# A change to a kernel

A Trainium2 kernel in raw Bass. Each change is traced through the code before it is run; then its result is given, and at the end why.

## The inputs

The reference program's inputs, by name, type and shape:

~~~text
L0_attn_a_hidden_states: float32 [2, 1024, 256]
L0_attn_a_Wq: float32 [256, 256]
L0_attn_a_bq: float32 [256]
L0_attn_a_Wk: float32 [256, 256]
L0_attn_a_bk: float32 [256]
L0_attn_a_Wv: float32 [256, 256]
L0_attn_a_bv: float32 [256]
L0_attn_a_Wo: float32 [256, 256]
L0_attn_a_bo: float32 [256]
L0_attn_b_wq: float32 [256, 256]
L0_attn_b_wk: float32 [256, 64]
L0_attn_b_wv: float32 [256, 64]
L0_attn_b_wo: float32 [256, 256]
L0_ffn_w_gate: float32 [256, 1024]
L0_ffn_w_up: float32 [256, 1024]
L0_ffn_w_down: float32 [1024, 256]
~~~

## The kernel

This version passes the check below. Parts that the changes do not touch are left out, as marked.

~~~python
from contextlib import ExitStack
import concourse.bass as bass
# ... lines 3 to 8 stand in the diff
P = 128
BATCH, SEQ, D = 2, 1024, 256
TOKENS = BATCH * SEQ
TILES = TOKENS // P
BT = SEQ // P
DK = D // P
HEADS, HD = 32, 8
KV_HEADS = 8
WINDOW = 128
MASK = -10000000000.0
SCALE = 1.0 / float(HD) ** 0.5
EPS = 1e-5
INNER = 1024
BANK = 512
HALF = SEQ // BANK
GH = 4
GPB = HEADS // GH
GROUPS = BATCH * GPB
PARTS = 3
BLOCKS = 6
RUNS = ((0, 3), (3, 2), (5, 1))
ROWS = HD * BLOCKS
PAR = 64
UNITS = HALF * BT
CHUNKS = GH * BT
CPH = CHUNKS // HALF
# ... lines 35 to 39 left out
PRING = 4
CH = TOKENS // BANK
CT = BANK // P
BAND_AT = 7 * P
AREA = 23552
TWO_ONES = (1.0019378662109375, -1.0058441162109375)
VW = 32
def masked_blocks(unit):
    qh, kt = divmod(unit, BT)
    return [(kind, kt + kind - qh * (BANK // P)) for kind in (0, 1)
            if kt + kind < BT and (kt + kind) // (BANK // P) == qh]
def chunk_of(c):
    qh, r = divmod(c, CPH)
    head, qt = divmod(r, BT // HALF)
    return qh, head, qt
EVENTS = GH * UNITS + 2 * HALF
# ... lines 56 to 74 left out
def share_banks():
    taken = [("ctx", 0, 0), ("turn", 0, 0)]
    freed = {("turn", 0, 0): turn_event(0, 0, 0)}
    for g in range(GROUPS):
        last = g == GROUPS - 1
        for u in range(UNITS):
            if u == TURN:
                taken.append(("turn", g, 1))
            if u == BT + TURN and not last:
                taken.append(("turn", g + 1, 0))
            for head in range(GH):
                taken.append(("exp", g, u, head))
                freed["exp", g, u, head] = exp_event(0, g, u, head, not last)
                if head == 1 and u % BT == LAG and (g or u >= BT):
                    taken.append(("ctx", g, u // BT))
        for qh in range(HALF):
# ... lines 91 to 95 left out
    bank, needs = {}, {}
    for n, user in enumerate(taken):
# ... lines 98 to 105 left out
BANK_OF, NEEDS = share_banks()
MASKED_UNITS = [u for u in range(UNITS) if masked_blocks(u)]
MPG = len(MASKED_UNITS)
def hybrid_kernel(nc, x_in, wq_a, bq_a, wk_a, bk_a, wv_a, bv_a, wo_a, bo_a,
                  wq_b, wk_b, wv_b, wo_b, w_gate, w_up, w_down, out):
    ctx = ExitStack()
    with ctx:
        def sb(name, shape, dt=F32):
            return ctx.enter_context(nc.sbuf_tensor(name, shape, dt))
        def sem(name):
            return ctx.enter_context(nc.semaphore(name))
        def dram(name, shape, dt):
            return nc.dram_tensor(name, shape, dt, kind="Internal").ap()
        q_stacks = dram("q_stacks", (GROUPS, GH, HD, BLOCKS, SEQ), BF16)
        k_stacks = dram("k_stacks", (GROUPS, GH, HD, BLOCKS, SEQ), BF16)
        k_stacks_b = dram("k_stacks_b", (GROUPS, HD, BLOCKS, SEQ), BF16)
        q_stacks_b = dram("q_stacks_b", (GROUPS, GH, HD, BLOCKS, SEQ), BF16)
        max_rows = dram("max_rows", (2, HALF, 2, PARTS, GH // 2 * BANK), BF16)
        ctx_rows = [dram(f"ctx_rows{a}", (GROUPS, GH, VW, SEQ), F32) for a in range(2)]
        inv_rows = [dram(f"inv_rows{a}", (BATCH, HEADS, SEQ), F32) for a in range(2)]
# ... lines 126 to 132 stand in the diff
        rstd = sb("rstd", [P, BT])
        eps = sb("eps", [P, 1])
        ident = sb("ident", [P, P])
        ident_bf = sb("ident_bf", [P, P], BF16)
# ... lines 137 to 150 stand in the diff
        nought = sb("nought", [P, HALF, CPH])
# ... lines 152 to 159 stand in the diff
            for size in shape:
                n *= size
            end = at + n * (4 if dt == F32 else 2) // 4
            assert end <= AREA, end
            v = area[:, at:end]
            if dt != F32:
                v = v.bitcast(dt)
            names = "abcd"[:len(shape)]
            return v.rearrange("p (" + " ".join(names) + ") -> p " + " ".join(names),
                               **dict(zip(names, shape))), end
        probs, at = carve(0, [PRING, GH, BANK], F32)
        ctx_sb, at = carve(at, [HALF, BANK], F32)
        k_max, at = carve(at, [2, GH, BANK], BF16)
        k_st_at = at
        k_st, at = carve(at, [2, GH // 2, SEQ], BF16)
        vaug_at = at
        vaug, at = carve(at, [2, BT, GH, VW], F32)
        q_st_at = at
        q_st, at = carve(at, [2, GH // 2, SEQ], BF16)
        at = q_st_at + GH * SEQ
        q_max_at = at
        q_max, at = carve(at, [2, GH, SEQ], BF16)
        q_max_end = at
        hid, at = carve(0, [2, INNER // P, BANK], F32)
        gated, at = carve(at, [2, BANK], F32)
        mag, at = carve(at, [4, BANK], F32)
        wins, at = carve(at, [6, BANK], BF16)
        tally, at = carve(at, [4, BANK], BF16)
        tally2, at = carve(at, [4, BANK], BF16)
        assert at <= q_st_at
        parts_low, at = carve(0, [4, PARTS, SEQ], BF16)
        resid_low, at = carve(at, [2, BANK], F32)
        assert at <= k_st_at
        parts_mid, at = carve(PRING * GH * BANK, [2, PARTS, SEQ], BF16)
        assert at <= k_st_at
        parts_top, at = carve(q_st_at + GH * SEQ // 2, [1, PARTS, SEQ], BF16)
        parts_high, at = carve(q_st_at, [2, PARTS, SEQ], BF16)
        assert at <= q_max_at
        resid = [[resid_low[:, i] for i in range(2)],
                 [wqkvo[i][:].rearrange("p k n -> p (k n)") for i in range(2)]]
        ctxn, at = carve(q_max_at, [2, DK, BANK], F32)
        inv, at = carve(at, [2, DK, BANK], F32)
        assert at <= q_max_end
        xn_b, at = carve(q_max_at + GH * SEQ // 2, [BT, D], F32)
        assert at <= q_max_end
# ... lines 205 to 210 stand in the diff
        x_loaded = [sem(f"x_loaded{c}") for c in range(CH)]
        w_loaded = [sem("wa_loaded"), sem("wb_loaded")]
        wqk_loaded = sem("wqk_loaded")
        wf_loaded = sem("wf_loaded")
        bias_loaded = sem("bias_loaded")
        lead_stored = sem("lead_stored")
        stacks_stored = [sem(f"stacks_stored{i}") for i in range(10)]
        max_loaded = [sem(f"max_stack_loaded{i}") for i in range(2)]
        st_loaded = [sem(f"stack_loaded{i}") for i in range(2)]
        mrow_stored = sem("mrow_stored")
        mrow_loaded = sem("mrow_loaded")
        ctx_stored = sem("ctx_stored")
        sums_loaded = sem("sums_loaded")
        inv_stored = sem("inv_stored")
        ctx_loaded = [sem(f"ctx_loaded{i}") for i in range(2)]
        out_stored = sem("out_stored")
        const_ready = sem("const_ready")
# ... lines 228 to 233 stand in the diff
        vaug_ready = sem("vaug_ready")
        max_ready, max_used = sem("max_ready"), sem("max_used")
        split_done, mparts_ready = sem("split_done"), sem("mparts_ready")
        mT_ready, bank_freed = sem("mT_ready"), sem("bank_freed")
        st_ready, masked, pv_done = (sem(s) for s in ("st_ready", "masked", "pv_done"))
        isums_ready, ctxn_ready, o_ready = sem("isums_ready"), sem("ctxn_ready"), sem("o_ready")
        mask_started, max_started = sem("mask_started"), sem("max_started")
        x_biased, x_attended, x_fed = sem("x_biased"), sem("x_attended"), sem("x_fed")
        gate_ready, up_ready, silu_done, hid_done, mag_done, wins_done, tally_done, tally2_done, sparse_done, down_ready = (
            sem(s) for s in ("gate_ready", "up_ready", "silu_done", "hid_done", "mag_done", "wins_done",
                             "tally_done", "tally2_done", "sparse_done", "down_ready"))
        QUARTERS = [
            [(0, 0, P), (1, 0, P), (0, 1, P), (1, 1, P)],
            [(0, 0, P), (1, 0, KV_HEADS * HD), (0, 1, P)],
# ... lines 248 to 250 left out
        VCH = [BT // 2, 1]
        VBASE = [0, BATCH * VCH[0]]
        def v_bank(a, b, v):
            if a:
                return 7 if b else 4
            return 4 + v if b == 0 and v < V_EARLY else 6 + v % 2
        ORDER = [[(0, 0), (1, 0), (0, 1), (1, 1), (2, 0), (3, 0), (2, 1), (3, 1)],
# ... lines 258 to 264 left out
        def turned_banks(k, c):
            if k == 2 and c == 3:
                return (0, 1)
            if k % 2 and c == 3:
                return (4, 5)
            return (2, 3) if (k == 2 and c == 2) or (k % 2 and c == 0) else (6, 7)
        O_BANKS = [(2, 3), (4, 5), (6, 7), (6, 7)]
# ... lines 272 to 278 left out
        V_TILES = BT // len(V_CHUNKS[1])
        P_CHUNKS = [range(0, CPH, 2), range(CPH + 2, CPH + 8, 2)]
        P_FIRST = [0, HALF + 1]
# ... lines 282 to 287 left out
        SLOT = [0, 1, 2, 3, 0, 1, 2, 3] + [4, 5, 9, 6, 7, 8]
        def stored(slot, pairs):
            return SD * SLOT[:pairs].count(slot)
# ... lines 291 to 294 left out
        def _(sp):
            def load_x(c):
                b, half = divmod(c, HALF)
                sp.dma_start(x[:, c * CT:(c + 1) * CT, :],
                             x_in[b, half * BANK:(half + 1) * BANK].rearrange("(t p) d -> p t d", p=P)
                             ).then_inc(x_loaded[c], 16)
            load_x(0)
            for w, src in zip(wqkvo, (wq_a, wk_a)):
                sp.dma_start(w[:], src.rearrange("(k p) n -> p k n", p=P)).then_inc(wqk_loaded, 16)
            load_x(1)
            for i, src in enumerate((bq_a, bk_a)):
                sp.dma_start(bqk[:, i, :], src.rearrange("(m p) -> p m", p=P),
                             allow_slow_non_contiguous=True).then_inc(bias_loaded, 16)
            for dst, src in ((bv_rows, bv_a), (bo_rows, bo_a)):
                sp.dma_start(dst[:], src.rearrange("(o d) -> o d", o=1).to_broadcast((P, D))).then_inc(bias_loaded, 16)
            load_x(2)
            load_x(3)
            for w, src in zip(wqkvo[2:], (wv_a, wo_a)):
                sp.dma_start(w[:], src.rearrange("(k p) n -> p k n", p=P)).then_inc(w_loaded[0], 16)
            def load_weights_b():
# ... lines 315 to 322 stand in the diff
                w, m, rows = QUARTERS[a][j]
                n = QBASE[a] + b * NQ[a] + j
                g0 = b * GPB + m * (P // HD // GH)
                for q_part, (blk, many) in enumerate(RUNS):
                    if w == 0:
                        src = parts[SLOT[n]][lo:hi, q_part:q_part + 1, :].to_broadcast((hi - lo, many, SEQ))
                    else:
                        src = parts[SLOT[n]][lo:hi, 0:many, :]
                    to = slice(blk, blk + many)
                    if a == 1 and w == 1:
                        dst = k_stacks_b[b * GPB:(b + 1) * GPB, :, to, :].rearrange("g d k t -> (g d) k t")
                    else:
                        stacks = ((q_stacks, k_stacks), (q_stacks_b, None))[a][w]
                        dst = stacks[g0 + lo // (GH * HD):g0 + hi // (GH * HD), :, :, to, :].rearrange(
                            "g h d k t -> (g h d) k t")
                    sp.dma_start(dst, src).then_inc(done, 16)
# ... lines 339 to 358 left out
            def store_first_stacks():
                for j in range(2):
                    split_whole(0, 0, j)
                    store_rows(0, 0, j, 0, GH * HD, lead_stored)
                sp.wait_ge(lead_stored, 2 * SD)
                load_max_stack(0, 0, 0)
                for j in range(2):
                    store_rows(0, 0, j, GH * HD, P, stacks_stored[SLOT[j]])
            def load_max_rows(a, g, buf):
                for row_half in range(2):
                    lo = PAR * row_half
# ... lines 370 to 381 left out
            def load_st_rows(a, g, buf):
                for par in range(2):
                    lo = PAR * par
# ... lines 385 to 401 left out
            def move_max(a, g, buf, qh):
# ... lines 403 to 409 left out
                for par in range(2):
                    lo = PAR * par + ROWS
# ... lines 412 to 466 left out
            for a in range(2):
# ... lines 468 to 491 left out
                sp.wait_ge(ctx_stored, 16 * (HALF * (GROUPS * a + GPB) + 1))
# ... lines 493 to 504 left out
                sp.wait_ge(ctx_stored, 16 * HALF * GROUPS * (a + 1))
# ... lines 506 to 508 left out
                for c in (HALF, HALF + 1):
# ... lines 510 to 512 left out
            for c in range(TILES // 2):
                sp.wait_ge(x_fed, 8 + c + 1)
                b, t = divmod(2 * c, BT)
# ... lines 516 to 519 left out
        def _(pe):
            def norm_transpose(k, c):
# ... lines 522 to 524 left out
                if k == 2 and c == 2:
                    pe.wait_ge(hid_done, 32)
# ... lines 527 to 530 left out
                for tp in range(2):
                    pe.wait_ge(ln_xn, CT * n + 2 * tp + 2)
                    if 2 * n + tp >= 2:
                        pe.wait_ge(ln_evac, 2 * n + tp - 1)
                    for t in range(2):
                        for d in range(DK):
                            mm = pe.transpose(psum[:, turned_banks(k, c)[tp], (t * DK + d) * P:(t * DK + d + 1) * P],
                                              xn_of(k, c)[:, c % 2 * CT + 2 * tp + t, d * P:(d + 1) * P], ident[:])
                    mm.then_inc(ln_tr, 1)
            def project_half(a, b, i):
                j, half = ORDER[a][i]
# ... lines 542 to 545 left out
                pe.wait_ge(ln_evac, 2 * (4 * 2 * a + HALF * b + half) + 2)
                if a == 1 and b == 1 and i < 3:
                    pe.wait_ge(hid_done, 32)
                else:
                    behind = 4 if a == 0 and b == 0 else 2
                    if n >= behind:
# ... lines 552 to 558 stand in the diff
                if a == 1:
                    pe.wait_ge(x_fed, 4 + 4 * b)
                elif b == 0 and v == 0:
                    pe.wait_ge(w_loaded[0], 32)
                elif b == 0 and v == V_EARLY:
                    pe.wait_ge(ln_evac, 8)
                width = (D, KV_HEADS * HD)[a]
                per = BANK // width
                n = VBASE[a] + b * VCH[a] + v
# ... lines 568 to 576 stand in the diff
            def max_scores(a, g, buf, c):
                qh, head, qt = chunk_of(c)
                tile, n = qh * (BT // HALF) + qt, CHUNKS * (GROUPS * a + g) + c
                if c == 0:
                    pe.wait_ge(max_loaded[buf], loads(GROUPS * a + g, buf))
                    if in_feed(a, g, c):
# ... lines 583 to 585 left out
                for half in (1, 0):
                    lo = PAR * half
                    mm = pe.matmul(psum[:, max_bank(a, g, c) + half, :],
                                   q_max[lo:lo + ROWS, buf, head, tile * P:(tile + 1) * P],
                                   k_max_b[lo:lo + ROWS, buf, :] if a else k_max[lo:lo + ROWS, buf, head, :],
                                   start=True, stop=True)
                mm.then_inc(max_ready, 1)
            def take_bank(a, *user):
                if NEEDS[user] is not None:
# ... lines 595 to 597 left out
            def turn_max(a, g, qh):
                n = HALF * (GROUPS * a + g) + qh
                pe.wait_ge(mparts_ready, n + 1)
                take_bank(a, "turn", g, qh)
                bank = psum[:, turn_bank(a, g, qh), :].bitcast(BF16)
                pe.transpose(bank[0:CPH * PARTS, 0:P], mparts[:, qh].rearrange("p a c i -> p (a c i)"),
                             ident_bf[:]).then_inc(mT_ready, 1)
            def scores(a, g, buf, u, head, ahead):
                qh, kt = divmod(u, BT)
                if head == 0 and u == 0:
                    pe.wait_ge(st_loaded[buf], loads(GROUPS * a + g, buf))
                if head == 0 and kt == 0:
                    pe.wait_ge(mrow_loaded, 32 * (HALF * (GROUPS * a + g) + qh + 1))
                take_bank(a, "exp", g, u, head)
                lo = PAR * (head % 2)
                pe.matmul(psum[:, BANK_OF["exp", g, u, head], :],
                          k_st[lo:lo + ROWS + PARTS, buf, 0 if a else head // 2, kt * P:(kt + 1) * P],
                          q_st[lo:lo + ROWS + PARTS, buf, head // 2, qh * BANK:(qh + 1) * BANK],
                          start=True, stop=True).then_inc(st_ready, 1)
            def times_v(a, g, buf, u, part, ahead):
                qh, kt = divmod(u, BT)
                if part == 0:
# ... lines 620 to 623 left out
                    if u == 0:
                        pe.wait_ge(vaug_ready, GROUPS * a + g + 1)
                    if kt == 0:
                        take_bank(a, "ctx", g, qh)
                cols = slice(part * BANK // 2, (part + 1) * BANK // 2)
                for head in range(GH):
                    mm = pe.matmul(psum[head * VW:(head + 1) * VW, BANK_OF["ctx", g, qh], cols], vaug[:, buf, kt, head, :],
                                   probs[:, u % PRING, head, cols], start=(kt == 0 and part == 0),
                                   stop=(kt == BT - 1), skip_group_check=True)
                if part == 1:
                    mm.then_inc(pv_done, 1)
            def group(a, g, buf, first=False, ahead=True):
                for u in range(UNITS):
                    if u == TURN:
                        turn_max(a, g, 1)
                    if u == BT + TURN and ahead:
                        turn_max(a, g + 1, 0)
                    if not ahead and TILE_AT <= u < TILE_AT + CT:
# ... lines 642 to 656 left out
            def project_tile(a, tile):
                c, t = divmod(tile, 4)
                pair = t // 2
                if t == 0:
                    pe.wait_ge(ctxn_ready, 4 * a + c + 1)
                if c == 3 and t % 2 == 0:
                    pe.wait_ge(x_attended, 8 * a + 4 + pair + 1)
                for m in range(DK):
                    mm = pe.matmul(psum[:, O_BANKS[c][pair], t % 2 * D:(t % 2 + 1) * D],
                                   ctxn[:, c % 2, m, t * P:(t + 1) * P], w_a[a][3][:, m, :],
                                   start=(m == 0), stop=(m == DK - 1))
                if t % 2:
                    mm.then_inc(o_ready, 1)
            def project_out(a, c):
                for t in range(4):
# ... lines 672 to 687 stand in the diff
                half = INNER // P // 2
                pe.wait_ge(sparse_done, 8 * f + 2 * c + last // half + 1)
# ... lines 690 to 696 stand in the diff
                    for t in range(2):
                        tok = (2 * pair + t) * P
                        to = psum[:, 4 + pair, t * D:(t + 1) * D]
                        for i in range(first, last + 1):
                            mm = pe.matmul(to, hid[:, c % 2, i, tok:tok + P], wd[:, i, :],
                                           start=(i == 0 and (c < 3 or t == 0)), stop=(i == INNER // P - 1),
                                           skip_group_check=(c == 3))
                        if t == 1 and last == INNER // P - 1:
                            mm.then_inc(down_ready, 1)
                        if leading:
                            max_scores(1, 0, 0, leading[2 * pair + t])
            def attend(a):
                if a == 0:
                    pe.wait_ge(rest_done, PCH[0])
                else:
                    pe.wait_ge(ln_evac, 2 * (4 * 2 + 2) + 2)
                    pe.wait_ge(rest_done, PBASE[1] + PCH[1] + 3)
                    pe.wait_ge(x_fed, 8)
                for c in range(CPH * a, LEAD):
# ... lines 716 to 720 left out
                    if c in V_CHUNKS[a]:
# ... lines 722 to 724 left out
                        else:
                            project_v(a, *divmod(V_EARLY + v, VCH[0]))
# ... lines 727 to 739 left out
                for u in range(UNITS - LAG, UNITS):
                    for part in range(2):
                        times_v(a, GROUPS - 1, 1, u, part, False)
            pe.wait_ge(const_ready, 1)
            for c in range(HALF):
# ... lines 745 to 753 left out
            for a in range(2):
                attend(a)
                project_out(a, 1)
                norm_transpose(2 * a + 1, 0)
                if a == 0:
                    pe.wait_ge(wf_loaded, 48)
                gate_up(a, 0, 0)
# ... lines 761 to 767 stand in the diff
                down(a, 0)
                gate_up(a, 1, 1)
                norm_transpose(2 * a + 1, 2)
                norm_transpose(2 * a + 1, 3)
                gate_up(a, 2, 0)
                if a == 0:
# ... lines 774 to 784 left out
                    down(a, 2, leading=range(0, 4))
                    gate_up(a, 3, 1, leading=range(4, 8))
                    down(a, 3, last=INNER // P // 2 - 1, leading=range(8, 12))
# ... lines 788 to 790 left out
                    down(a, 3, first=INNER // P // 2, leading=range(12, 16))
                else:
# ... lines 793 to 797 left out
                    down(a, 3, last=INNER // P // 2 - 1)
                    down(a, 3, first=INNER // P // 2)
        @block.scalar
        def _(act):
            def norm(k, c):
                n, lo = 4 * k + c, c % 2 * CT
                act.wait_ge(ln_mv, n + 1)
                if n == 0:
                    act.wait_ge(const_ready, 1)
# ... lines 807 to 816 stand in the diff
                j, half = ORDER[a][i]
                w, m, rows = QUARTERS[a][j]
                n, s = PBASE[a] + b * PCH[a] + i, QBASE[a] + b * NQ[a] + j
                if SLOT[s] in SLOT[:s] and half == 0:
                    act.wait_ge(stacks_stored[SLOT[s]], stored(SLOT[s], s))
# ... lines 822 to 826 left out
                if a == 1 and b == 1 and j == 2 and half == 0:
# ... lines 828 to 830 left out
                dst = parts[SLOT[s]][0:rows, 0, half * BANK:(half + 1) * BANK]
                if a == 0:
                    act.activation(dst, psum[0:rows, proj_bank(a, b, i), :], ACT.Identity,
                                   bias=bqk[:, w, m:m + 1]).then_inc(hi_done, 1)
                else:
                    act.copy(dst, psum[0:rows, proj_bank(a, b, i), :]).then_inc(hi_done, 1)
            def middle(a, b, i):
                j, half = ORDER[a][i]
# ... lines 839 to 841 left out
                act.copy(parts[SLOT[s]][0:rows, 1, half * BANK:(half + 1) * BANK],
# ... lines 843 to 848 left out
            def exps(a, g, u, ahead, like):
# ... lines 850 to 852 left out
                for head in range(GH):
                    act.wait_ge(st_ready, GH * (UNITS * G + u) + head + 1)
                    act.activation(probs[:, u % PRING, head, :],
                                   psum[:, BANK_OF["exp", like, u, head], :], ACT.Exp,
                                   scale=SCALE).then_inc(bank_freed, 1)
            def copy_turned(a, g, qh, like):
                n = HALF * (GROUPS * a + g) + qh
# ... lines 860 to 862 left out
                bank = psum[:, turn_bank(a, like, qh), :].bitcast(BF16)
                act.copy(mT[:, qh, :], bank[0:CPH * PARTS, 0:P]).then_inc(bank_freed, 1)
            def copy_ctx(a, g, qh, like):
                n = HALF * (GROUPS * a + g) + qh
                act.wait_ge(pv_done, UNITS * (GROUPS * a + g) + (qh + 1) * BT)
                if not isinstance(g, int) or n >= 2:
                    act.wait_ge(ctx_stored, 16 * (n - 1))
                act.copy(ctx_sb[:, qh, :], psum[:, BANK_OF["ctx", like, qh], :]).then_inc(bank_freed, 1)
# ... lines 871 to 885 left out
            def silu_and_size(f, c, h, turned=None):
                if c == 0 and h == 0:
                    act.wait_ge(ctx_stored, 16 * HALF * GROUPS * (f + 1))
                for r in range(5):
                    n = 32 * f + 8 * c + 4 * h + r
                    if r < 4:
                        act.wait_ge(gate_ready, n + 1)
                        if n >= 2:
                            act.wait_ge(hid_done, n - 1)
                        act.activation(gated[:, r % 2, :], psum[:, r % 2, :], ACT.Silu).then_inc(silu_done, 1)
                    if r == 4 and turned:
                        copy_transposed(*turned)
                    if r:
                        act.wait_ge(hid_done, n)
# ... lines 900 to 938 left out
            for a in range(2):
# ... lines 940 to 959 left out
                silu_and_size(a, 2, 1, turned=None if a else (2, 1))
# ... lines 961 to 976 left out
        def _(dve):
            def measure(k, c):
                n, lo = 4 * k + c, c % 2 * CT
# ... lines 980 to 985 left out
                if n >= 2:
                    dve.wait_ge(ln_xn, CT * (n - 1))
                for t in range(CT):
                    ins = dve.bn_stats(stats[:, lo + t, :], x[:, c * CT + t, :])
                ins.then_inc(ln_stats, 1)
                dve.wait_ge(ln_stats, n + 1)
                for t in range(CT):
                    ins = dve.bn_aggr(mv[:, lo + t, :], stats[:, lo + t, :])
                ins.then_inc(ln_mv, 1)
            def scale(k, c):
                n, lo = 4 * k + c, c % 2 * CT
# ... lines 997 to 999 left out
                dve.reciprocal(rstd[:, lo:lo + CT], std[:, lo:lo + CT]).then_inc(ln_rstd, 1)
                dve.wait_ge(ln_rstd, n + 1)
                for t in range(CT):
                    if n >= 2 and t % 2 == 0:
                        dve.wait_ge(ln_tr, 2 * (n - 2) + t // 2 + 1)
                    dve.tensor_scalar(xn_of(k, c)[:, lo + t, :], x[:, c * CT + t, :], mv[:, lo + t, 0:1],
                                      rstd[:, lo + t:lo + t + 1], ALU.subtract, ALU.mult).then_inc(ln_xn, 1)
# ... lines 1007 to 1024 stand in the diff
                w, m, rows = QUARTERS[a][j]
                n, s = PBASE[a] + b * PCH[a] + i, QBASE[a] + b * NQ[a] + j
                dve.wait_ge(hi_done, n + 1)
                hi = parts[SLOT[s]][0:rows, 0, half * BANK:(half + 1) * BANK]
                if n >= 2:
                    dve.wait_ge(lo_done, n - 1)
                if a == 0:
                    dve.scalar_tensor_tensor(out=resid[a][n % 2][0:rows, :], in0=psum[0:rows, proj_bank(a, b, i), :],
                                             scalar=bqk[:, w, m:m + 1], in1=hi, op0=ALU.add,
                                             op1=ALU.subtract).then_inc(rest_done, 1)
                else:
                    dve.tensor_tensor(resid[a][n % 2][0:rows, :], psum[0:rows, proj_bank(a, b, i), :], hi,
                                      ALU.subtract).then_inc(rest_done, 1)
            def low(a, b, i):
                j, half = ORDER[a][i]
# ... lines 1040 to 1042 left out
                dve.tensor_tensor(parts[SLOT[s]][0:rows, 2, half * BANK:(half + 1) * BANK],
                                  resid[a][n % 2][0:rows, :],
                                  parts[SLOT[s]][0:rows, 1, half * BANK:(half + 1) * BANK],
                                  ALU.subtract).then_inc(lo_done, 1)
# ... lines 1047 to 1051 left out
            def maxima(a, g, c):
# ... lines 1053 to 1055 left out
                col = (head % 2) * (CPH // 2) + (head // 2) * (BT // HALF) + qt
                if r == 0 and (not isinstance(g, int) or G >= 1):
                    dve.wait_ge(mparts_ready, HALF * (G - 1) + qh + 1)
                dve.wait_ge(max_ready, CHUNKS * G + c + 1)
                bank = max_bank(a, g, c)
                slot = psum[:, bank:bank + 2, :].rearrange("p b c -> p (b c)")
                if a == 0:
                    dve.tensor_reduce(mneg[:, qh, col:col + 1], slot, AX.X, ALU.max, negate=True).then_inc(max_used, 1)
                else:
# ... lines 1065 to 1067 left out
                    at = BAND_AT - P * (qh * (BT // HALF) + qt)
                    dve.tensor_tensor_reduce(band_out[:, c % 2, :], slot, band[:, at:at + SEQ], 1.0, -3.0e38,
# ... lines 1070 to 1079 left out
            def add_attention(a, c):
                for pair in range(2):
                    n = 2 * c + pair
                    dve.wait_ge(o_ready, 8 * a + n + 1)
                    xs = x[:, 2 * n:2 * n + 2, :].rearrange("p t d -> p (t d)")
                    dve.tensor_tensor(xs, psum[:, O_BANKS[c][pair], :], xs, ALU.add).then_inc(x_attended, 1)
            def gated_product(f, c, h, r):
                n = 4 * (8 * f + 2 * c + h) + r
                if c >= 2 and h == 0 and r == 0:
                    dve.wait_ge(down_ready, 8 * f + 2 * (c - 1))
                dve.wait_ge(up_ready, n + 1)
# ... lines 1091 to 1097 stand in the diff
                    if between:
                        maxima(1, 0, between[r])
                dve.wait_ge(mag_done, 4 * (n0 + 1))
                if n0:
                    dve.wait_ge(tally2_done, 4 * n0)
                for lo, w0, w1 in ((0, 0, 3), (1, 3, 5), (2, 5, 6)):
# ... lines 1104 to 1109 stand in the diff
                if leading:
                    maxima(1, 0, leading[0])
                if n0:
                    dve.wait_ge(sparse_done, n0)
                for r, (i, j, op) in enumerate(((0, 1, ALU.add), (3, 4, ALU.add), (5, 1, ALU.subtract),
                                                (2, 4, ALU.add))):
                    dve.tensor_tensor(tally[:, r, :], wins[:, i, :], wins[:, j, :], op).then_inc(tally_done, 1)
                if follower:
                    gated_product(f, *follower, 1)
                if leading:
                    maxima(1, 0, leading[1])
                if splits:
                    split_step(1, 0, splits[0])
                if scaled:
                    scale(*scaled)
                for r, (i, op) in enumerate(((2, ALU.add), (0, ALU.subtract), (3, ALU.subtract), (5, ALU.add))):
                    dve.wait_ge(tally_done, 4 * n0 + r + 1)
                    dve.tensor_tensor(tally2[:, r, :], tally[:, r, :], wins[:, i, :], op).then_inc(tally2_done, 1)
                if leading:
                    maxima(1, 0, leading[2])
                if splits:
                    split_step(1, 0, splits[1])
                for r, (need, op) in enumerate(((2.0, ALU.is_ge), (1.0, ALU.is_ge), (0.0, ALU.is_ge),
# ... lines 1133 to 1137 left out
                if leading:
                    maxima(1, 0, leading[3])
                for i in splits[2:]:
                    split_step(1, 0, i)
            def add_down(f, c, leading=()):
                for pair in range(2):
                    if leading:
                        maxima(1, 0, leading[2 * pair])
                    dve.wait_ge(down_ready, 8 * f + 2 * c + pair + 1)
                    xs = x[:, 4 * c + 2 * pair:4 * c + 2 * pair + 2, :]
                    dve.tensor_tensor(xs, psum[:, 4 + pair, :].rearrange("p (t d) -> p t d", t=2), xs,
                                      ALU.add).then_inc(x_fed, 1)
                    if leading[2 * pair + 1:]:
                        maxima(1, 0, leading[2 * pair + 1])
            def attend(a):
                for c in range(CPH * a, CHUNKS):
# ... lines 1154 to 1159 left out
                    if a == 0 and c in V_CHUNKS[a]:
                        copy_v(a, *divmod(V_EARLY + V_CHUNKS[a].index(c), VCH[0]))
                group(a, 0)
                with dve.Fori(0, GPB // 2) as i:
                    group(a, 2 * i + 1)
                    group(a, 2 * i + 2)
                with dve.Fori(GPB // 2, (GROUPS - 2) // 2) as i:
# ... lines 1167 to 1172 stand in the diff
            norm(0, 1)
            norm(0, 2)
            dve.wait_ge(bias_loaded, 64)
            for i in range(4):
                split_step(0, 0, i)
            low(0, 0, 3)
# ... lines 1179 to 1183 left out
                copy_v(0, 0, v)
            for a in range(2):
                attend(a)
                if a == 0:
                    dve.wait_ge(x_biased, 1)
# ... lines 1189 to 1197 stand in the diff
                add_attention(a, 2)
                hidden(a, 1, 0, begun=2)
                add_attention(a, 3)
                norm(2 * a + 1, 2)
                norm(2 * a + 1, 3)
# ... lines 1203 to 1209 stand in the diff
                add_down(a, 1)
                if a == 0:
                    measure(2, 1)
                    split_step(1, 0, 0)
                    scale(2, 1)
                    split_step(1, 0, 1)
                    split_step(1, 0, 2)
                    hidden(a, 2, 1, splits=range(3, PCH[1] + 1))
                    copy_v(1, 0, 0)
                    hidden(a, 3, 0, leading=range(0, 4))
                    add_down(a, 2)
                    measure(2, 2)
                    hidden(a, 3, 1, between=range(4, 8), leading=range(8, 12), scaled=(2, 2))
                    for i in range(3):
                        split_step(1, 1, i)
                    add_down(a, 3, leading=range(12, 15))
# ... lines 1226 to 1229 left out
                else:
                    hidden(a, 2, 1, follower=(3, 0))
                    hidden(a, 3, 0, begun=2, follower=(3, 1))
                    hidden(a, 3, 1, begun=2)
# ... lines 1234 to 1236 left out
        def _(pool):
            pool.memset(ident[:], 0.0).then_inc(const_step, 1)
            pool.wait_ge(const_step, 1)
            pool.affine_select(out=ident[:], in_=ident[:], compare_op=ALU.not_equal, fill=1.0, base=0,
# ... lines 1241 to 1244 left out
            pool.memset(eps[:], EPS).then_inc(const_ready, 1)
            def extend_v(a, g, buf):
                G = GROUPS * a + g
                if not isinstance(g, int) or g >= 2:
                    pool.wait_ge(pv_done, UNITS * (G - 1))
# ... lines 1250 to 1256 stand in the diff
                    src = src.rearrange("p k (h d) -> p k h d", h=1).to_broadcast((P, BT, GH, HD))
                pool.tensor_copy(vaug[:, buf, :, :, 0:HD], src).then_inc(vaug_ready, 1)
            def low(a, b, i):
                j, half = ORDER[a][i]
                w, m, rows = QUARTERS[a][j]
                n, s = PBASE[a] + b * PCH[a] + i, QBASE[a] + b * NQ[a] + j
                pool.wait_ge(mid_done, n + 1)
                pool.tensor_tensor(parts[SLOT[s]][0:rows, 2, half * BANK:(half + 1) * BANK],
                                  resid[a][n % 2][0:rows, :],
                                  parts[SLOT[s]][0:rows, 1, half * BANK:(half + 1) * BANK],
                                  ALU.subtract).then_inc(lo_done, 1)
            def split_max(a, g, qh):
                G = GROUPS * a + g
                n = HALF * G + qh
# ... lines 1271 to 1278 left out
                pool.tensor_tensor(view(mres1), view(mneg), mparts[:, qh, :, 0, :],
                                   ALU.subtract).then_inc(split_done, 1)
# ... lines 1281 to 1283 left out
                pool.tensor_tensor(view(mres2), view(mres1), mparts[:, qh, :, 1, :],
                                   ALU.subtract).then_inc(split_done, 1)
                pool.wait_ge(split_done, s0 + 4)
                pool.tensor_tensor(mparts[:, qh, :, 2, :], view(mres2), view(nought), ALU.add).then_inc(mparts_ready, 1)
            def mask_probs(a, g, u, ahead):
                pool.wait_ge(bank_freed, exp_event(a, g, u, GH - 1, ahead) + 1)
                pool.sem_inc(mask_started, 1)
                for kind, tile in masked_blocks(u):
                    v = probs[:, u % PRING, :, tile * P:(tile + 1) * P]
                    if kind == 0:
                        ins = pool.affine_select(out=v, in_=v, compare_op=ALU.is_ge, fill=0.0, base=0,
                                                 pattern=[[0, GH], [-1, P]], channel_multiplier=1)
                    else:
                        ins = pool.affine_select(out=v, in_=v, compare_op=ALU.is_gt, fill=0.0, base=0,
# ... lines 1298 to 1317 left out
            for a in range(2):
# ... lines 1319 to 1321 left out
                pool.memset(area[:, vaug_at:q_st_at], 1.0).then_inc(vaug_set, 1)
# ... lines 1323 to 1332 left out
                if a == 0:
                    split_max(a, 0, 0)
                    pool.wait_ge(bias_loaded, 64)
                    pool.wait_ge(ln_xn, BATCH * BT)
# ... lines 1337 to 1360 left out
    for i, (shape, dtype) in enumerate(_OUTS):
# ... lines 1362 to 1366 left out
~~~

## The check

Each version is built for the chip and then run in the instruction-level simulator with its race detector on. The run must end, and the outputs must be finite and agree with the reference within bounds. A version can fail by a data race, a semaphore race, a deadlock, NaN or inf, wrong values, a read of memory that it has not written, or a refusal by the build. The simulator fills memory that was never written with NaN and refuses most reads of bytes that still belong to an earlier tile.

## Change 1, to the kernel above

~~~diff
--- before.py
+++ after.py
@@ -3,6 +3,7 @@
 from concourse import mybir
 F32 = mybir.dt.float32
 BF16 = mybir.dt.bfloat16
+F32R = mybir.dt.float32r
 ALU = mybir.AluOpType
 ACT = mybir.ActivationFunctionType
 AX = mybir.AxisListType
@@ -126,7 +127,8 @@
         x = sb("x", [P, TILES, D])
         xn = sb("xn", [P, BT, D])
         band_out = xn[:].rearrange("p (s t) d -> p s (t d)", s=2)
-        xnT = sb("xnT", [P, DK, TOKENS])
+        xnT_at = nc.sbuf_base
+        xnT = sb("xnT", [P, CH, DK, BANK])
         stats = sb("stats", [P, BT, 6])
         mv = sb("mv", [P, BT, 2])
         std = sb("std", [P, BT])
@@ -137,14 +139,16 @@
         wqkvo = [sb(f"wqkvo{i}", [P, DK, D]) for i in range(4)]
         wqo_b = [sb(f"wqo_b{i}", [P, DK, D]) for i in range(2)]
         wkv_b = [sb(f"wkv_b{i}", [P, DK, KV_HEADS * HD]) for i in range(2)]
-        wg = sb("wg", [P, DK, INNER])
-        wu = sb("wu", [P, DK, INNER])
+        wu_hi = sb("wu_hi", [P, DK, INNER // P, P], F32R)
+        wu_lo = sb("wu_lo", [P, DK, INNER // P, P], F32R)
         wd = sb("wd", [P, INNER // P, D])
         bqk = sb("bqk", [P, 2, DK])
         bv_rows = sb("bv_rows", [P, D])
         bo_rows = sb("bo_rows", [P, D])
         band = sb("band", [P, 15 * P])
-        vsb = sb("vsb", [P, GROUPS, BT, GH * HD])
+        vsb_at = nc.sbuf_base
+        vsb_a = sb("vsb_a", [P, GROUPS, BT, GH * HD])
+        vsb_b = sb("vsb_b", [P, GROUPS, BT, HD])
         mneg = sb("mneg", [P, HALF, CPH])
         mres1 = sb("mres1", [P, HALF, CPH])
         mres2 = sb("mres2", [P, HALF, CPH])
@@ -152,8 +156,10 @@
         mparts = sb("mparts", [P, HALF, 2, PARTS, CPH // 2], BF16)
         k_max_b = sb("k_max_b", [P, 2, BANK], BF16)
         mT = sb("mT", [CPH * PARTS, HALF, P], BF16)
+        sums_at = nc.sbuf_base
         sums = sb("sums", [P, BATCH, 2 * P])
         isums = sb("isums", [P, BATCH, 2 * P])
+        area_at = nc.sbuf_base
         area = sb("area", [P, AREA])
         def carve(at, shape, dt):
             n = 1
@@ -205,6 +211,19 @@
         parts_far, at = carve(q_max_at + GH * SEQ // 2, [1, PARTS, SEQ], BF16)
         parts = ([parts_low[:, i] for i in range(4)] + [parts_high[:, i] for i in range(2)]
                  + [parts_mid[:, i] for i in range(2)] + [parts_top[:, 0], parts_far[:, 0]])
+        def over(name, at, shape):
+            return nc.alloc_sbuf_tensor_at(name, shape, F32R, offset=at)
+        wg_hi = over("wg_hi", vsb_at, [P, DK, INNER // P, P])
+        wg_lo = over("wg_lo", vsb_at + 4 * DK * INNER, [P, DK, INNER // P, P])
+        CHUNK_BYTES = 4 * DK * BANK
+        xd_at = [(xnT_at, xnT_at + CHUNK_BYTES),
+                 (area_at + 4 * q_st_at, area_at + 4 * q_st_at + CHUNK_BYTES),
+                 (area_at + 4 * q_st_at + 3 * CHUNK_BYTES, sums_at),
+                 (xnT_at + 2 * CHUNK_BYTES, xnT_at + 3 * CHUNK_BYTES)]
+        xd_hi = [over(f"xd_hi{c}", at, [P, DK, BANK]) for c, (at, _) in enumerate(xd_at)]
+        xd_lo = [over(f"xd_lo{c}", at, [P, DK, BANK]) for c, (_, at) in enumerate(xd_at)]
+        w_raw = [xnT[:, 2 * i:2 * i + 2].rearrange("p c k t -> p (c k t)").rearrange("p (k n) -> p k n", k=DK)
+                 for i in range(2)]
         def xn_of(k, c):
             return xn_b if k == 2 and c >= 2 else xn
         psum = ctx.enter_context(nc.psum_tensor("psum", [P, 8, BANK], F32))
@@ -228,6 +247,7 @@
         const_step, ones_set, vaug_set = sem("const_step"), sem("ones_set"), sem("vaug_set")
         ln_stats, ln_mv, ln_sd, ln_rstd, ln_xn = (sem(s) for s in ("ln_stats", "ln_mv", "ln_sd", "ln_rstd", "ln_xn"))
         ln_tr, ln_evac = sem("ln_tr"), sem("ln_evac")
+        whole_hi, whole_split, xd_split = sem("whole_hi"), sem("whole_split"), sem("xd_split")
         proj_ready, hi_done, rest_done, mid_done, lo_done = (
             sem(s) for s in ("proj_ready", "hi_done", "rest_done", "mid_done", "lo_done"))
         v_ready, v_done = sem("v_ready"), sem("v_done")
@@ -315,8 +335,8 @@
                 for w, src in zip((*wqo_b, *wkv_b), (wq_b, wo_b, wk_b, wv_b)):
                     sp.dma_start(w[:], src.rearrange("(k p) n -> p k n", p=P)).then_inc(w_loaded[1], 16)
             def load_dense_weights():
-                for w, src in ((wg, w_gate), (wu, w_up)):
-                    sp.dma_start(w[:], src.rearrange("(k p) n -> p k n", p=P)).then_inc(wf_loaded, 16)
+                for w, src in zip(w_raw, (w_gate, w_up)):
+                    sp.dma_start(w, src.rearrange("(k p) n -> p k n", p=P)).then_inc(wf_loaded, 16)
                 sp.dma_start(wd[:].rearrange("p (h r) n -> p h r n", h=2),
                              w_down.rearrange("(h p r) n -> p h r n", h=2, r=4)).then_inc(wf_loaded, 16)
             def store_rows(a, b, j, lo, hi, done):
@@ -552,7 +572,7 @@
                         pe.wait_ge(rest_done, n - behind + 1)
                 for k in range(DK):
                     mm = pe.matmul(psum[0:rows, proj_bank(a, b, i), :], w_a[a][w][:, k, m * P:m * P + rows],
-                                   xnT[:, k, b * SEQ + half * BANK:b * SEQ + (half + 1) * BANK],
+                                   xnT[:, HALF * b + half, k, :],
                                    start=(k == 0), stop=(k == DK - 1))
                 mm.then_inc(proj_ready, 1)
             def project_v(a, b, v, tiles=None):
@@ -568,9 +588,9 @@
                 if n >= 2:
                     pe.wait_ge(v_done, n - 1)
                 for t in tiles or range(per):
-                    tok = b * SEQ + (v * per + t) * P
+                    c, tok = divmod(b * SEQ + (v * per + t) * P, BANK)
                     for k in range(DK):
-                        mm = pe.matmul(psum[:, v_bank(a, b, v), t * width:(t + 1) * width], xnT[:, k, tok:tok + P],
+                        mm = pe.matmul(psum[:, v_bank(a, b, v), t * width:(t + 1) * width], xnT[:, c, k, tok:tok + P],
                                        w_a[a][2][:, k, :], start=(k == 0), stop=(k == DK - 1))
                 if not tiles or tiles[-1] == per - 1:
                     mm.then_inc(v_ready, 1)
@@ -672,16 +692,35 @@
                     project_tile(a, 4 * c + t)
             def gate_up(f, c, h, leading=(), rows=range(4)):
                 pe.wait_ge(ln_evac, 2 * (4 * (2 * f + 1) + c) + 2)
+                if f == 0 and c == 0 and h == 0:
+                    pe.wait_ge(whole_split, 2 * DK)
+                pair = ((wg_hi, wg_lo, 0, gate_ready), (wu_hi, wu_lo, 2, up_ready))
+                def times_high(w_hi, w_lo, to, r):
+                    for part in (w_hi, w_lo):
+                        for k in range(DK):
+                            pe.matmul(to, part[:, k, 4 * h + r, :], xd_hi[c][:, k, :],
+                                      start=(part is w_hi and k == 0), stop=False)
+                def times_low(w_hi, to, r, done):
+                    for k in range(DK):
+                        mm = pe.matmul(to, w_hi[:, k, 4 * h + r, :], xd_lo[c][:, k, :], start=False,
+                                       stop=(k == DK - 1))
+                    mm.then_inc(done, 1)
                 for r in rows:
                     n = 32 * f + 8 * c + 4 * h + r
-                    cols = slice(h * 4 * P + r, (h + 1) * 4 * P, 4)
-                    for w, base, done in ((wg, 0, gate_ready), (wu, 2, up_ready)):
-                        if n >= 2:
-                            pe.wait_ge(hid_done, n - 1)
-                        for k in range(DK):
-                            mm = pe.matmul(psum[:, base + r % 2, :], w[:, k, cols],
-                                           xnT[:, k, c * BANK:(c + 1) * BANK], start=(k == 0), stop=(k == DK - 1))
-                        mm.then_inc(done, 1)
+                    if n >= 2:
+                        pe.wait_ge(hid_done, n - 1)
+                    if r == 0 and h == 0:
+                        for w_hi, w_lo, base, done in pair:
+                            if c == 0 and base == 2:
+                                pe.wait_ge(xd_split, 2 * (4 * f + c) + 2)
+                            times_high(w_hi, w_lo, psum[:, base + r % 2, :], r)
+                        pe.wait_ge(xd_split, 2 * (4 * f + c) + 2)
+                        for w_hi, w_lo, base, done in pair:
+                            times_low(w_hi, psum[:, base + r % 2, :], r, done)
+                    else:
+                        for w_hi, w_lo, base, done in pair:
+                            times_high(w_hi, w_lo, psum[:, base + r % 2, :], r)
+                            times_low(w_hi, psum[:, base + r % 2, :], r, done)
                     if leading:
                         max_scores(1, 0, 0, leading[r])
             def down(f, c, first=0, last=INNER // P - 1, leading=()):
@@ -690,7 +729,7 @@
                 if f == 0 and c == 2 and first == 0:
                     pe.wait_ge(v_done, VBASE[1] + VCH[1])
                 if c == 1:
-                    pe.wait_ge(ln_evac, 2 * (4 * (2 * f + 1) + 3) + 2)
+                    pe.wait_ge(xd_split, 2 * (4 * f + 3) + 2)
                 for pair in range(2):
                     if c and first == 0:
                         pe.wait_ge(x_fed, 8 * f + 2 * (c - 1) + pair + 1)
@@ -761,7 +800,7 @@
                 pe.wait_ge(bank_freed, freed_by(a, GROUPS))
                 norm_transpose(2 * a + 1, 1)
                 gate_up(a, 0, 1)
-                pe.wait_ge(ln_evac, 2 * (4 * (2 * a + 1) + 1) + 2)
+                pe.wait_ge(xd_split, 2 * (4 * a + 1) + 2)
                 project_out(a, 2)
                 gate_up(a, 1, 0)
                 project_out(a, 3)
@@ -807,10 +846,12 @@
                 act.activation(std[:, lo:lo + CT], mv[:, lo:lo + CT, 1], ACT.Sqrt, bias=eps[:]).then_inc(ln_sd, 1)
             def copy_transposed(k, c):
                 n = 4 * k + c
+                if k == 1 and c == 0:
+                    act.wait_ge(whole_split, 2 * DK)
                 for tp in range(2):
                     act.wait_ge(ln_tr, 2 * n + tp + 1)
-                    act.copy(xnT[:, :, (c * CT + 2 * tp) * P:(c * CT + 2 * tp + 2) * P].rearrange(
-                        "p d (t c) -> p d t c", t=2),
+                    to = xd_hi[c] if k % 2 else xnT[:, c]
+                    act.copy(to[:, :, 2 * tp * P:(2 * tp + 2) * P].rearrange("p d (t c) -> p d t c", t=2),
                         psum[:, turned_banks(k, c)[tp], :].rearrange("p (t d c) -> p d t c", t=2, d=DK)
                     ).then_inc(ln_evac, 1)
             def high(a, b, i):
@@ -1007,18 +1048,38 @@
             def norm(k, c):
                 measure(k, c)
                 scale(k, c)
+            def residue(k, c):
+                for tp in range(2):
+                    dve.wait_ge(ln_evac, 2 * (4 * k + c) + tp + 1)
+                    cols = slice(2 * tp * P, (2 * tp + 2) * P)
+                    dve.tensor_tensor(xd_lo[c][:, :, cols].rearrange("p d (t c) -> p d t c", t=2),
+                                      psum[:, turned_banks(k, c)[tp], :].rearrange("p (t d c) -> p d t c", t=2, d=DK),
+                                      xd_hi[c][:, :, cols].bitcast(F32).rearrange("p d (t c) -> p d t c", t=2),
+                                      ALU.subtract).then_inc(xd_split, 1)
+            def split_dense_weights():
+                dve.wait_ge(wf_loaded, 48)
+                dve.wait_ge(vaug_ready, GROUPS)
+                pairs = [(w_raw[i][:, k, :].rearrange("p (h c r) -> p h r c", h=2, r=4),
+                          hi[:, k].rearrange("p (h r) c -> p h r c", h=2),
+                          lo[:, k].rearrange("p (h r) c -> p h r c", h=2))
+                         for i, (hi, lo) in enumerate(((wg_hi, wg_lo), (wu_hi, wu_lo))) for k in range(DK)]
+                for whole, hi, lo in pairs:
+                    dve.tensor_copy(hi, whole).then_inc(whole_hi, 1)
+                for n, (whole, hi, lo) in enumerate(pairs):
+                    dve.wait_ge(whole_hi, n + 1)
+                    dve.tensor_tensor(lo, whole, hi.bitcast(F32), ALU.subtract).then_inc(whole_split, 1)
             def copy_v(a, b, v):
                 dve.wait_ge(v_ready, VBASE[a] + b * VCH[a] + v + 1)
                 bank = psum[:, v_bank(a, b, v), :]
                 if a == 0:
                     dve.tensor_tensor(
-                        vsb[:, b * GPB:(b + 1) * GPB, 2 * v:2 * v + 2, :].rearrange("p g k c -> p k g c"),
+                        vsb_a[:, b * GPB:(b + 1) * GPB, 2 * v:2 * v + 2, :].rearrange("p g k c -> p k g c"),
                         bank.rearrange("p (k g c) -> p k g c", k=2, g=GPB),
                         bv_rows[:].rearrange("p (o g c) -> p o g c", o=1, g=GPB).to_broadcast((P, 2, GPB, GH * HD)),
                         ALU.add).then_inc(v_done, 1)
                 else:
                     dve.tensor_copy(
-                        vsb[:, b * GPB:(b + 1) * GPB, :, 0:HD].rearrange("p g k c -> p k g c"),
+                        vsb_b[:, b * GPB:(b + 1) * GPB, :, :].rearrange("p g k c -> p k g c"),
                         bank.rearrange("p (k g c) -> p k g c", k=BT, g=GPB)).then_inc(v_done, 1)
             def rest(a, b, i):
                 j, half = ORDER[a][i]
@@ -1091,7 +1152,7 @@
                 dve.wait_ge(silu_done, n + 1)
                 dve.tensor_tensor(hid[:, c % 2, 4 * h + r, :], psum[:, 2 + r % 2, :], gated[:, r % 2, :],
                                   ALU.mult).then_inc(hid_done, 1)
-            def hidden(f, c, h, follower=None, begun=0, leading=(), between=(), splits=(), scaled=()):
+            def hidden(f, c, h, follower=None, begun=0, leading=(), between=(), splits=(), scaled=(), turned=()):
                 n0 = 8 * f + 2 * c + h
                 for r in range(begun, 4):
                     gated_product(f, c, h, r)
@@ -1104,6 +1165,8 @@
                     k = w1 - w0
                     dve.tensor_tensor(wins[:, w0:w1, :], mag[:, lo:lo + 1, :].to_broadcast((P, k, BANK)),
                                       mag[:, lo + 1:4, :], ALU.is_ge).then_inc(wins_done, 1)
+                    if turned and lo == 0:
+                        residue(*turned)
                 dve.wait_ge(wins_done, 3 * (n0 + 1))
                 if follower:
                     gated_product(f, *follower, 0)
@@ -1167,6 +1230,8 @@
                     group(a, 2 * i + 1)
                     group(a, 2 * i + 2)
                 invert_sums(a, 0)
+                if a == 0:
+                    split_dense_weights()
                 divide_ctx(a, 0)
                 divide_ctx(a, 1)
             norm(0, 0)
@@ -1189,9 +1254,11 @@
                 add_attention(a, 0)
                 norm(2 * a + 1, 0)
                 add_attention(a, 1)
+                residue(2 * a + 1, 0)
                 norm(2 * a + 1, 1)
                 invert_sums(a, 1)
                 hidden(a, 0, 0, follower=(0, 1))
+                residue(2 * a + 1, 1)
                 divide_ctx(a, 2)
                 divide_ctx(a, 3)
                 hidden(a, 0, 1, follower=(1, 0), begun=2)
@@ -1203,7 +1270,8 @@
                 add_down(a, 0)
                 if a == 0:
                     measure(2, 0)
-                hidden(a, 1, 1, follower=(2, 0))
+                hidden(a, 1, 1, follower=(2, 0), turned=(2 * a + 1, 2))
+                residue(2 * a + 1, 3)
                 if a == 0:
                     scale(2, 0)
                 hidden(a, 2, 0, begun=2)
@@ -1250,7 +1318,7 @@
                 if isinstance(g, int) and g < 2:
                     pool.wait_ge(v_done, VBASE[a] + (g + 1) * VCH[a])
                 pool.wait_ge(vaug_set, a + 1)
-                src = vsb[:, g, :, 0:(GH * HD, HD)[a]]
+                src = (vsb_a, vsb_b)[a][:, g]
                 if a == 0:
                     src = src.rearrange("p k (h d) -> p k h d", d=HD)
                 else:
~~~

### Trace

1. The hunks in order.
   - F32R name added.
   - `xnT` becomes [P, CH, DK, BANK], still 16384 B.
   - `wg`/`wu` leave; `wu_hi`/`wu_lo` take their bytes; `vsb` splits into `vsb_a` and `vsb_b`.
   - `sums_at` and `area_at` are recorded.
   - Overlays are added: `wg_hi`, `wg_lo`, `xd_hi`, `xd_lo`, `w_raw`.
   - Three semaphores are added: `whole_hi`, `whole_split`, `xd_split`.
   - The dense load goes to `w_raw`; projections index `xnT` by chunk.
   - `gate_up` becomes a three-product F32R sum with new waits; `down` and the main PE stream wait on `xd_split`.
   - `copy_transposed` writes `xd_hi` for odd k.
   - DVE gains `residue` and `split_dense_weights`, with calls; `copy_v` and `extend_v` are renamed onto the split buffers.

2. Space, since 4096 B are added.
   - `x`+`xn`+`xnT` = 40960; `stats` to `ident_bf` = 192+64+32+32+32+512+256 = 1120, giving 42080.
   - `wqkvo` 8192, `wqo_b` 4096, `wkv_b` 1024, `wu_*` 16384, `wd` 8192: 79968.
   - `bqk` padded 32, bias rows 2048, `band` 7680: 89728.
   - `vsb_a` 16384, `vsb_b` 4096: 110208.
   - The four small F32 tensors (512), `mparts` 192, `k_max_b` 2048, `mT` 512, `sums`+`isums` 4096: 117568.
   - `area` 94208: 211776. The Trainium skill's SBUF page gives about 208 KiB usable, 212992 B. It fits by about 1,200 B.

3. Do the overlays stay inside their hosts? `wg_hi` and `wg_lo` are 8192 B each, exactly `vsb_a`. Each `xd` is 4096 B. `xd1` is at `q_st` bytes 0..8192, `xd_hi2` at 12288..16384, ending at `q_max_at`. `xd_lo2` covers `sums` plus `isums`, 4096 B. `xd0` is on `xnT` chunks 0 and 1, `xd3` on 2 and 3. All fit.

4. `wg_*` over `vsb_a`. The last readers are Pool's 16 `extend_v` calls for a=0. `dve.wait_ge(vaug_ready, GROUPS)` asks for 16, so all are complete. Layer b's `copy_v(1, ...)` writes `vsb_b`, and `extend_v` reads the same one. Pool does not need DVE's split to advance, so this wait makes no cycle.

5. Weight split indexing. `(h c r) -> h r c` puts column 512h+4c+r at tile 4h+r, column c, matching the old `slice(h * 4 * P + r, ..., 4)`. `whole_hi` rises once per copy, 1..4, and each subtraction waits n+1. `whole_split` ends at 4 = 2*DK, the value that PE and ACT await. Both operands of the new matmuls are F32R, written as F32R by DVE or ACT.

6. `w_raw` over `xnT`: are the layer-a projections finished when the DMA lands? `load_dense_weights` writes chunks 0..3. Its call site and the waits before it are in left-out SP lines. The printed lines show neither an early call nor a missing wait. On the other end, `copy_transposed(1, 0)` waits `whole_split` 4 before overwriting the raw weights, and residue 0 waits on that copy.

7. PSUM readers after transposes: ACT and now DVE read each turned bank.
   - c=0, banks 2,3: the up product waits `xd_split` 2 before bank 2; bank 3 comes later in PE order.
   - c=1, banks 6,7: PE waits `2*(4a+1)+2` = 4 before `project_out(a, 2)`.
   - c=2, banks 6,7: `gate_up(2, 0)` waits 6 before later users.
   - c=3, banks 4,5: `down` c=1 waits 8.
   - Might ACT and DVE share a bank at once? Each residue waits `ln_evac` for its own tp, so ACT is in the other bank. Closed.

8. Counts for f=1: residues add two per chunk, eight per f. c=0 waits 2*4+2 = 10, c=3 waits 16. `ln_evac` in `residue(3, 0)` starts at 2*12+1 = 25, as the copy's numbering does.

9. `xd` reads against later writers.
   - `xd0`: `copy_transposed(2, 0)` and (2, 1) follow transposes that PE issues after both c=0 gate calls; matmuls finish in program order by the Trainium skill's TensorE page.
   - `xd3`: `norm_transpose(2, 2)` waits `hid_done` 32, so every f=0 gate matmul is consumed before chunk 2 is overwritten. (2, 3) follows.
   - `xd1` against parts slots 4 and 5: the ACT write waits on projections, later on PE than `gate_up(1, 1)`.
   - `xd_hi2` (12288..16384) crosses `parts_top` (8192..14336), slot 8, used for b=1 only. Its projection follows the c=2 gate work.
   - `xd_hi1` over `q_st`: PE waits for freed banks before transpose (1, 1), and ACT has waited `st_ready` for each score.

10. `xd_lo2` over `sums`/`isums`. `residue(1, 2)` follows `divide_ctx(a, 3)` on DVE, which uses inverses that went out through `inv_rows` and came back. The exact SP waits are left out; the data path itself needs the store finished first. The next `sums` load belongs to a=1 attention, long after the c=2 gates.

11. Deadlock around the DVE insertions.
   - `residue(1, 0)` needs transpose (1, 0), whose `ln_xn` comes from the preceding `norm`. It stands before `norm(1, 1)`; whether ACT takes its own `norm(1, 1)` ahead of that copy is in left-out lines.
   - `residue(1, 2)` sits inside `hidden(1, 1)` after the `mag_done` wait and before the follower (2, 0). PE's `gate_up(2, 0)` needs `xd_split` 6, which that residue supplies, so no cycle there.
   - `residue(1, 3)` comes after follower rows 0 and 1; those need only 6. `down(a, 1)` needs 8, later on PE.
   - `split_dense_weights` waits `wf_loaded` 48, a DMA total of three loads.

12. Start flags. `times_high` starts only at `w_hi`, k=0; `times_low` stops at the last k. Row 0 opens banks 0 and 2 together, different banks, so no group clears another's bits. The only product left out is low times low, far below fp32 noise.

13. Weighing. The riskiest printed access is `copy_transposed(2, 2)` over `xd_hi3`, closed by the `hid_done` 32 wait. The rest of the risk is in the unseen call place of the dense load and the unseen ACT order. The printed lines show no fault, so a pass is forecast.

Verdict before the run: it passes the check (chance of passing: 73 in 100).

### Result

The version passed the check. It also gave the right result on a Trainium2 chip.

## Why change 1 passed

A near version failed with a data race:

~~~text
PsumBankConflict: PSUM bank conflict (core 0): PE WRITE(psum) and the earlier DVE READ(psum) both use PSUM bank 2, partitions 0-31, and nothing orders them: the earlier instruction is DVE instruction #625 and engine PE is only synchronized with DVE instructions through #622.
Prior Instruction I-18491 : DVE TensorTensor wait:S[ln_evac]>=9 out=[dt.float32r@xd_lo0_55_set:[[1024, 128], [512, 2], [1, 256]]] in=[dt.float32@psum_set+1024:[[4096, 128], [128, 2], [256, 2], [1, 128]], dt.float32@xd_hi0_51_set:[[1024, 128], [512, 2], [1, 256]]] op=AluOpType.subtract  update:S[xd_split]++1
[cut]
~~~

From that version to this one:

~~~diff
--- before.py
+++ after.py
@@ -712,4 +712,6 @@
                     if r == 0 and h == 0:
                         for w_hi, w_lo, base, done in pair:
+                            if c == 0 and base == 2:
+                                pe.wait_ge(xd_split, 2 * (4 * f + c) + 2)
                             times_high(w_hi, w_lo, psum[:, base + r % 2, :], r)
                         pe.wait_ge(xd_split, 2 * (4 * f + c) + 2)
~~~

The tightest place is bank 2 at the first dense chunk. For odd k and c = 0, `turned_banks` gives `(2, 3)`. ACT copies each turned bank to `xd_hi0`, and DVE's `residue` now reads the same bank again. The up product of `gate_up` at r = 0 writes bank `base + r % 2` = 2. Its `ln_evac` wait covers ACT's copy only.

The near version's message shows this. The DVE subtraction that waits `ln_evac` >= 9 = 2*(4*1+0)+0+1, the first of `residue(1, 0)`, reads bank 2, and PE writes that bank with nothing ordering the two. There the only `xd_split` wait of row 0 stood after both `times_high` calls.

The added `if c == 0 and base == 2: pe.wait_ge(xd_split, 2 * (4 * f + c) + 2)` comes before the up product. It waits for 2 at f = 0 and 10 at f = 1, so both of the residue's reads are complete. The gate product can go first, since it writes bank 0. Bank 3 is written at r = 1, later on PE. For c = 1 to 3 the turned banks are 6, 7 or 4, 5, outside the gate and up banks.

The rule is in the Trainium skill's PSUM page: two engines on one bank and quadrant must be ordered, even read against write. The message enforces it. How the near version behaves on a chip was not run.

The trace in hindsight. The forecast was right. Step 7 decided it: "the up product waits `xd_split` 2 before bank 2", with bank 3 later in PE order. Step 13 calls `copy_transposed(2, 2)` over `xd_hi3` the riskiest access, while the near run broke at bank 2. Steps 6, 10 and 11 rested on left-out SP or ACT lines: when the raw weights are loaded, when `sums` is free, and in which order ACT takes its norm and copy. The pass settles these for the simulated run. Step 12's "far below fp32 noise" was a guess, as F32R's precision is not printed; the result shows only that the outputs are within bounds.

To carry over. When a second engine is added as a reader of a PSUM bank, check that the next writer of that bank is ordered after the new reader's read before its first matmul there, not only before a later product of the same row.
